# A change to a kernel

A Trainium2 kernel in raw Bass. Each change is traced through the code before it is run; then its result is given, and at the end why.

## The inputs

From the reference program:

~~~python
kernel_name = 'mk_xattn_seq_d2_seqx_r2_2a613f'
~~~

The reference program's inputs, by name, type and shape:

~~~text
x: float32 [2, 2048, 512]
ctx_1024: float32 [2, 77, 512]
mask_BxSxS2_ik0: int32 [2, 2048, 77]
L0_xattn_Wq: float32 [512, 512]
L0_xattn_bq: float32 [512]
L0_xattn_Wk: float32 [512, 512]
L0_xattn_bk: float32 [512]
L0_xattn_Wv: float32 [512, 512]
L0_xattn_bv: float32 [512]
L1_xattn_W_qkv: float32 [1536, 512]
L1_xattn_b_qkv: float32 [1536]
L1_xattn_W_o: float32 [512, 512]
L1_xattn_b_o: float32 [512]
L1_xattn_ln_gamma: float32 [512]
L1_xattn_ln_beta: float32 [512]
~~~

## The kernel

This version passes the check below. Parts that the changes do not touch are left out, as marked.

~~~python
from contextlib import ExitStack
import concourse.bass as bass
from concourse import mybir
F32 = mybir.dt.float32
F32R = mybir.dt.float32r
I32 = mybir.dt.int32
ALU = mybir.AluOpType
ACT = mybir.ActivationFunctionType
AX_X = mybir.AxisListType.X
BATCH, SEQ, DIM, KEYS = 2, 2048, 512, 77
HEADS = 16
HEAD_DIM = DIM // HEADS
P = 128
CH = DIM // P
GROUP_HEADS = P // HEAD_DIM
TILES = 4
BLOCK = TILES * P
BLOCKS = BATCH * SEQ // BLOCK
UNITS = BLOCKS * CH
GCOLS = GROUP_HEADS * KEYS
KC = GROUP_HEADS
TAIL = P - KEYS
REST = KEYS - TAIL
BROWS = REST + KEYS
QUERY = OUTPUT = 3 * CH + 2
NEG = -1000000000.0
LN_EPS = 1e-05
SCALE = 1.0 / float(HEAD_DIM) ** 0.5
TURN = 2 * CH
OUT_END = {0: (0, 2, 5, 8), 1: (8, 14, 19, 24), 2: (24, 28, 35, 42), 3: (42, 46, 51, 56)}
OUT_AT = {1: (0, 14, 18, 22), 2: (22, 28, 36, 42), 3: (42, 44, 51, 56)}
STEPS = UNITS + 2
WARM = 8
SPLIT = P - KEYS
CHUNKS = 3
CHUNK = ((0, P), (P, 3 * KEYS), (3 * KEYS, GCOLS))
SHIFT = 2 * KEYS - P
SHIFTED = SHIFT + KEYS
LAST = BLOCKS - 1
def xattn_kernel(nc, xT, x, mask, ctxT, w0k, w0q, w0v, w1q, w1k, w1v, w1o, cols, rows, out):
    with ExitStack() as ctx:
        def sb(name, shape, dt=F32, stack=ctx):
            return stack.enter_context(nc.sbuf_tensor(name, shape, dt))
        def sem(name):
            return ctx.enter_context(nc.semaphore(name))
        with ExitStack() as prep:
            raw1 = sb("raw1", [P, CH, DIM], F32, prep)
            raw3 = sb("raw3", [P, CH, DIM], F32, prep)
            ctxT_sb = sb("ctxT_sb", [P, CH, BATCH * KEYS], F32, prep)
            v1T = sb("v1T", [P, CH, BATCH * KEYS], F32, prep)
            rest = sb("rest", [KEYS, BATCH, DIM], F32R, prep)
            v0T = sb("v0T", [P, CH, BATCH * KEYS], F32, prep)
            v0o = sb("v0o", [KEYS, BATCH, DIM], F32, prep)
            k0T = sb("k0T", [P, CH, BATCH * KEYS], F32, prep)
            raw0 = sb("raw0", [P, CH, DIM], F32, prep)
            bq0_wide = sb("bq0_wide", [P, CH, P], F32, prep)
            bo_sb = sb("bo_sb", [P, DIM], F32, prep)
            before_y = 4 * CH * BLOCK + KC * BLOCK + 2 * TILES * GCOLS
            taken = 3 * CH * DIM + 2 * BATCH * DIM + 4 * CH * BATCH * KEYS + CH * P + DIM
            sb("unused", [P, before_y - taken], F32, prep)
            raw2 = sb("raw2", [P, CH, DIM], F32, prep)
        ct_h = sb("ct_h", [P, 2, CH, BLOCK], F32R)
        ct_l = sb("ct_l", [P, 2, CH, BLOCK], F32R)
        pt = sb("pt", [P, CHUNKS, BLOCK])
        pt_1 = sb("pt_1", [KEYS, BLOCK])
        prob = sb("prob", [P, 2, TILES, GROUP_HEADS, KEYS])
        y = sb("y", [P, TILES, DIM])
        wq_h = sb("wq_h", [P, CH, DIM], F32R)
        wq_l = sb("wq_l", [P, CH, DIM], F32R)
        wo_h = sb("wo_h", [P, CH, DIM], F32R)
        wo_l = sb("wo_l", [P, CH, DIM], F32R)
        a0 = sb("a0", [P, CH, BATCH * KEYS])
        c0 = sb("c0", [P, BATCH * KEYS])
        u_a = sb("u_a", [P, BATCH, DIM], F32R)
        u_b = sb("u_b", [BROWS, BATCH, DIM], F32R)
        v0_a = sb("v0_a", [P, BATCH, DIM], F32R)
        v0_b = sb("v0_b", [BROWS, BATCH, DIM], F32R)
        k1T = sb("k1T", [P, CH, BATCH * KEYS])
        v1 = sb("v1", [KEYS, BATCH, DIM])
        v1_2 = sb("v1_2", [SHIFTED, BATCH, CH, HEAD_DIM])
        cols_sb = sb("cols_sb", [P, 6, CH])
        rows_sb = sb("rows_sb", [P, 2, DIM])
        bk1_scaled = sb("bk1_scaled", [P, CH])
# ... lines 84 to 110 left out
        ps_q = ctx.enter_context(nc.psum_tensor("ps_q", [P, 512], F32))
        ps_s = ctx.enter_context(nc.psum_tensor("ps_s", [P, GROUP_HEADS, 512], F32))
        ps_t = ctx.enter_context(nc.psum_tensor("ps_t", [P, 512], F32))
        ps_pv = ctx.enter_context(nc.psum_tensor("ps_pv", [P, 512], F32))
        ps_out = ctx.enter_context(nc.psum_tensor("ps_out", [P, 512], F32))
        bank = [ps_q, ps_s[:, 0], ps_s[:, 1], ps_s[:, 2], ps_s[:, 3], ps_t, ps_pv, ps_out]
        last_out = bank[1:5]
        ld_ctx, ld_cols, ld_rows = sem("ld_ctx"), sem("ld_cols"), sem("ld_rows")
        ld_w0k, ld_w0q = [sem(f"ld_w0k{c}") for c in range(CH)], [sem(f"ld_w0q{c}") for c in range(CH)]
        ld_w0v, ld_w1q = sem("ld_w0v"), sem("ld_w1q")
        ld_w1k, ld_w1v, ld_w1o = sem("ld_w1k"), sem("ld_w1v"), sem("ld_w1o")
        ld_xT, ld_mask, ld_bo = sem("ld_xT"), sem("ld_mask"), sem("ld_bo")
        ld_x = [sem(f"ld_x{t}") for t in range(TILES)]
        ld_last = sem("ld_last")
        u_copied, v0_copied = sem("u_copied"), sem("v0_copied")
        u_stacked, v0_stacked, p0_stacked = [sem("u_stacked0"), sem("u_stacked1")], sem("v0_stacked"), sem("p0_stacked")
        v1_zero, v1_moved, pt_moved = sem("v1_zero"), sem("v1_moved"), sem("pt_moved")
        stored = [sem(f"stored{t}") for t in range(TILES)]
        mm_k0T, mm_a0, mm_c0, mm_v0T = sem("mm_k0T"), sem("mm_a0"), sem("mm_c0"), sem("mm_v0T")
        mm_v0, mm_u, mm_k1T, mm_v1T, mm_v1 = sem("mm_v0"), sem("mm_u"), sem("mm_k1T"), sem("mm_v1T"), sem("mm_v1")
        k0T_ready, v0T_ready, k1T_ready, v1T_ready = sem("k0T_ready"), sem("v0T_ready"), sem("k1T_ready"), sem("v1T_ready")
        wq_h_ready, wo_h_ready, u_h_ready = sem("wq_h_ready"), sem("wo_h_ready"), sem("u_h_ready")
        bk1_ready = sem("bk1_ready")
        a0_ready, c0_ready, bq0_ready, u_ready, v0o_ready = sem("a0_ready"), sem("c0_ready"), sem("bq0_ready"), sem("u_ready"), sem("v0o_ready")
        v0_h_ready, v0_ready = sem("v0_h_ready"), sem("v0_ready")
        v1_ready, wo_ready = sem("v1_ready"), sem("wo_ready")
        wq_ready, wq_l_ready, warm_ready = sem("wq_ready"), sem("wq_l_ready"), sem("warm_ready")
        ident_zero, ident_ready, const_ready = sem("ident_zero"), sem("ident_ready"), sem("const_ready")
        q_done, s_done, t_done, pv_done, out_done = sem("q_done"), sem("s_done"), sem("t_done"), sem("pv_done"), sem("out_done")
        l0_done, p0t_done = sem("l0_done"), sem("p0t_done")
        q_ready, exp_done, pt_ready, cth_ready = sem("q_ready"), sem("exp_done"), sem("pt_ready"), sem("cth_ready")
# ... lines 142 to 153 left out
        def units(i, k):
            return TURN * i + k
        def chunks(i, k, c):
            return CHUNKS * units(i, k) + c
        def heads(i, k, h):
            return GROUP_HEADS * TURN * i + GROUP_HEADS * k + h
        def blocks(i, b):
            return 2 * i + b
        def wait(eng, semaphore, count):
            if not (type(count) is int and count <= 0):
                eng.wait_ge(semaphore, count)
        def unit_exists(i, k):
            return type(i) is not int or 0 <= k < UNITS
        def is_last(i, b):
            return type(i) is int and b == LAST
        def block_exists(i, b):
            return type(i) is not int or 0 <= b < BLOCKS
        def run(eng, step):
            for k in range(STEPS):
                step(0, k)
        def part3(a_h, a_l, b_h, b_l):
            return ((a_h, b_h), (a_l, b_h), (a_h, b_l))
        def f32(ap):
            return ap.bitcast(F32)
        def wide(ap, n):
            return ap.unsqueeze(2).to_broadcast([ap.shape[0], ap.shape[1], n])
        block = ctx.enter_context(nc.Block())
        @block.sync
        def _(sp):
            sp.dma_start(ctxT_sb[:], ctxT.rearrange("(c p) k -> p c k", p=P)).then_inc(ld_ctx, 16)
            for c in range(0, CH, 2):
                sp.dma_start(raw0[:, c], w0k.rearrange("(c p) e -> c p e", p=P)[c]).then_inc(ld_w0k[c], 16)
            for c in range(CH):
                sp.dma_start(raw1[:, c], w0q.rearrange("(c p) e -> c p e", p=P)[c]).then_inc(ld_w0q[c], 16)
            sp.dma_start(x_raw[:].rearrange("p c t -> p (c t)"), xT[0, 0]).then_inc(ld_xT, 16)
            sp.dma_start(mask_sb[:].rearrange("p t k -> p (t k)"), mask[0, 0]).then_inc(ld_mask, 16)
            sp.dma_start(raw3[:], w0v.rearrange("(c p) e -> p c e", p=P)).then_inc(ld_w0v, 16)
            sp.dma_start(raw2[:], w1q.rearrange("(c p) e -> p c e", p=P)).then_inc(ld_w1q, 16)
            sp.wait_ge(mm_k0T, CH)
            sp.dma_start(raw0[:], w1k.rearrange("(c p) e -> p c e", p=P)).then_inc(ld_w1k, 16)
            flat = rows.rearrange("(o n) -> o n", o=1)
            sp.dma_start(bo_sb[:], flat[:, 2 * DIM:3 * DIM].to_broadcast([P, DIM])).then_inc(ld_bo, 16)
            sp.wait_ge(mm_a0, CH)
            sp.dma_start(raw1[:], w1v.rearrange("(c p) e -> p c e", p=P)).then_inc(ld_w1v, 16)
            def next_x(i, b, first, last):
                if not block_exists(i, b + 1):
                    return
                j = i + (b + 1) // 2
                wait(sp, xl_ready, CH * blocks(i, b) + last)
                wait(sp, l0_done, blocks(i, b + 1))
                sp.dma_start(x_raw[:, first:last].rearrange("p c t -> p (c t)"),
                             xT[(b + 1) % 2, j, :, first * BLOCK:last * BLOCK]).then_inc(ld_xT, 16)
            def next_mask(i, b):
                if not block_exists(i, b + 1):
                    return
                j = i + (b + 1) // 2
                wait(sp, sel0_done, blocks(i, b + 1))
                sp.dma_start(mask_sb[:].rearrange("p t k -> p (t k)"), mask[(b + 1) % 2, j]).then_inc(ld_mask, 16)
            def load_rows(i, b, t):
                if not block_exists(i, b) or is_last(i, b):
                    return
                wait(sp, stored[t], 16 * blocks(i, b))
                sp.dma_start(y[:, t, :], x[b % 2, TILES * (i + b // 2) + t]).then_inc(ld_x[t], 16)
            def stored_rows(b, t):
                if b == LAST - 1 and t >= 2:
                    return last_beta_done, t - 1
                return beta_done, TILES * b + t + 1
            def store(i, b, t):
                if not block_exists(i, b):
                    return
                wait(sp, *stored_rows(b, t))
                sp.dma_start(out[b % 2, i + b // 2, t], y[:, t, :]).then_inc(stored[t], 16)
            def move(to, frm, done):
                sp.dma_start(f32(to), f32(frm)).then_inc(done, 16)
            def stack_weights(a, b, own, done, remaining, count):
                sp.wait_ge(remaining, count)
                move(a[KEYS:P, own], rest[0:TAIL, own], done)
                move(b[KEYS:BROWS, own], rest[TAIL:KEYS, own], done)
            def stack_probs(i, b):
                if not block_exists(i, b):
                    return
                wait(sp, p0h_ready, blocks(i, b) + 1)
                move(p0_a[KEYS:P, b % 2], p0_a[0:TAIL, b % 2], p0_stacked)
                move(p0_b[KEYS:BROWS, b % 2], p0_a[TAIL:KEYS, b % 2], p0_stacked)
            stack_weights(u_a, u_b, slice(0, 1), u_stacked[0], u_ready, 1)
            next_x(0, 0, 0, 2)
            next_x(0, 0, 2, CH)
            next_mask(0, 0)
            sp.dma_start(raw3[:], w1o.rearrange("(c p) e -> p c e", p=P)).then_inc(ld_w1o, 16)
            sp.dma_start(rows_sb[:].rearrange("p a d -> p (a d)"),
                         flat[:, 0:2 * DIM].to_broadcast([P, 2 * DIM])).then_inc(ld_rows, 16)
            stack_weights(v0_a, v0_b, slice(0, BATCH), v0_stacked, v0_ready, BATCH)
            sp.wait_ge(v1_ready, BATCH)
            by_heads = v1[:].rearrange("p b (g h d) -> p b g h d", h=GROUP_HEADS, d=HEAD_DIM)
            for v in range(BATCH):
                sp.dma_start(v1_2[SHIFT:SHIFTED, v], by_heads[:, v, :, 2]).then_inc(v1_moved, 16)
            def gather(i, k, c):
                if not unit_exists(i, k) or k == UNITS - 1:
                    return
                wait(sp, pt_ready, chunks(i, k, c) + 1)
                if c == 0:
                    sp.dma_start(pt_1[0:SPLIT], pt[KEYS:P, 0]).then_inc(pt_moved, 16)
                else:
                    sp.dma_start(pt_1[SPLIT:KEYS], pt[0:SHIFT, 1]).then_inc(pt_moved, 16)
            def step(i, k):
                g, b = k % CH, k // CH
                if g == 3:
                    next_x(i, b + 1, 2, CH)
                    next_mask(i, b + 1)
                gather(i, k - 1, 0)
                if g == 3:
                    stack_probs(i, b + 1)
                gather(i, k - 1, 1)
                if k == 1:
                    stack_weights(u_a, u_b, slice(1, 2), u_stacked[1], u_ready, 2)
                if k == 3:
                    sp.wait_ge(mm_u, BATCH)
                    sp.wait_ge(wq_ready, 2)
                    sp.wait_ge(wq_l_ready, 2)
                    load_rows(i, 0, 0)
                if g == 2:
                    next_x(i, b + 1, 0, 2)
                if g == 3:
                    store(i, b - 1, 0)
                if k == 4:
                    for t in range(1, TILES):
                        load_rows(i, 0, t)
                if g == 3 and b == LAST - 1:
                    sp.wait_ge(xl_ready, CH * BLOCKS)
                    sp.wait_ge(xh_ready, CH * BLOCKS)
                    last_x = x[LAST % 2, TILES * (LAST // 2):TILES * (LAST // 2 + 1)]
                    sp.dma_start(last_y[:], last_x.rearrange("t p d -> p t d")).then_inc(ld_last, 16)
                if g == 0:
                    store(i, b - 2, 1)
                if g == 1:
                    store(i, b - 2, 2)
                    store(i, b - 2, 3)
                if b > 1 and k < UNITS:
                    if g < 2:
                        load_rows(i, b - 1, g)
                    if g == 2:
                        load_rows(i, b - 1, 2)
                        load_rows(i, b - 1, 3)
# ... lines 297 to 304 left out
        def _(pool):
            def x_rest(i, b, c):
                if not block_exists(i, b):
                    return
                wait(pool, xh_ready, CH * blocks(i, b) + c + 1)
                nc.gpsimd.tensor_tensor(x_l[:, b % 2, c], x_raw[:, c], f32(x_h[:, b % 2, c]), ALU.subtract).then_inc(xl_ready, 1)
# ... lines 311 to 314 left out
            nc.gpsimd.memset(minus_half[:], -0.5).then_inc(const_ready, 1)
            nc.gpsimd.memset(v1_2[0:SHIFT], 0.0).then_inc(v1_zero, 1)
            for c in range(CH):
                x_rest(0, 0, c)
# ... lines 319 to 321 left out
            def wo_rest(c):
                pool.wait_ge(wo_h_ready, c + 1)
                nc.gpsimd.tensor_tensor(wo_l[:, c], raw3[:, c], f32(wo_h[:, c]), ALU.subtract).then_inc(wo_ready, 1)
            def scale_probs(i, k, h):
                if not unit_exists(i, k):
# ... lines 327 to 344 left out
            def last_root(n):
                pool.wait_ge(last_ve_done, n - 1)
                nc.gpsimd.tensor_tensor(last_rs[:, n - 2:n - 1], last_ve[:, n - 2:n - 1], minus_half[:, 0:1], ALU.pow).then_inc(last_rs_done, 1)
            def step(i, k):
                g, b = k % CH, k // CH
                if k == CH:
                    pool.wait_ge(ld_rows, 16)
                if g == 1 and k <= UNITS:
                    affine(i, b - 2, 3)
                scale_probs(i, k, 0)
                if g == 0 and k < UNITS:
                    root(i, b - 2, 1)
                if k == UNITS - 1:
                    last_root(2)
                scale_probs(i, k, 1)
                if g == 2:
                    x_rest(i, b + 1, 2)
                if g == 3:
                    affine(i, b - 1, 0)
                scale_probs(i, k, 2)
                if g == 1:
                    x_rest(i, b + 1, 0)
                if g == 2:
                    root(i, b - 1, 0)
                scale_probs(i, k, 3)
                if g == 0 and k < UNITS:
                    affine(i, b - 2, 2)
                if g == 1:
                    x_rest(i, b + 1, 1)
                if g == 2:
                    x_rest(i, b + 1, 3)
                if g == 3:
                    affine(i, b - 1, 1)
                if k == UNITS - 1:
                    last_root(3)
                if k == 0:
                    wo_rest(0)
                    wo_rest(1)
                    wo_rest(2)
                if k == 3:
                    wo_rest(3)
# ... lines 386 to 390 left out
        def _(act):
            act.dma_start(cols_sb[:].rearrange("p a c -> p (a c)"), cols).then_inc(ld_cols, 16)
            for c in range(1, CH, 2):
                act.dma_start(raw0[:, c], w0k.rearrange("(c p) e -> c p e", p=P)[c]).then_inc(ld_w0k[c], 16)
            def leave(banks, made, to, bias, ready, scale=1.0, first=0, last=CH):
                for c in range(first, last):
                    act.wait_ge(made, c // 2 + 1)
                    src = banks[c // 2][:, 0:2 * BATCH * KEYS].rearrange("p (e k) -> p e k", e=2)[:, c % 2]
                    nc.scalar.activation(to[:, c], src, ACT.Identity, bias=bias[:, c:c + 1], scale=scale).then_inc(ready, 1)
            def round_first_x():
                act.wait_ge(ld_xT, 16)
                for c in range(CH):
                    nc.scalar.activation(x_h[:, 0, c], x_raw[:, c], ACT.Copy).then_inc(xh_ready, 1)
            def exp0(i, b):
                if not block_exists(i, b):
                    return
                wait(act, sub0_done, blocks(i, b) + 1)
                nc.scalar.activation(m0[:], m0[:], ACT.Exp).then_inc(exp0_done, 1)
            def round_p0(i, b):
                if not block_exists(i, b):
                    return
                wait(act, p0t_done, blocks(i, b) + 1)
                nc.scalar.activation(p0_a[0:KEYS, b % 2], ps_pv[0:KEYS, :], ACT.Copy).then_inc(p0h_ready, 1)
            def round_q(i, k):
                if not unit_exists(i, k):
                    return
                wait(act, q_done, units(i, k) + 1)
                nc.scalar.activation(q[:, k % 2], ps_q[:], ACT.Identity,
                                     bias=cols_sb[:, 3, k % CH:k % CH + 1]).then_inc(q_ready, 1)
            act.wait_ge(ld_cols, 16)
            nc.scalar.activation(bk1_scaled[:], cols_sb[:, 4], ACT.Copy, scale=SCALE).then_inc(bk1_ready, 1)
            for c in range(CH):
                act.wait_ge(mm_k0T, c + 1)
                nc.scalar.activation(k0T[:, c], bank[1 + c][:, 0:BATCH * KEYS], ACT.Identity,
                                     bias=cols_sb[:, 1, c:c + 1]).then_inc(k0T_ready, 1)
            round_first_x()
            def round_wq(first, last):
                act.wait_ge(ld_w1q, 16)
                for c in range(first, last):
                    nc.scalar.activation(wq_h[:, c], raw2[:, c], ACT.Copy).then_inc(wq_h_ready, 1)
            def round_u(b):
                act.wait_ge(mm_u, b + 1)
                nc.scalar.activation(u_a[0:KEYS, b], bank[5 + 2 * b][0:KEYS, :], ACT.Copy).then_inc(u_h_ready, 1)
            round_wq(0, 2)
            leave(bank[3:5], mm_v0T, v0T, cols_sb[:, 2], v0T_ready, first=0, last=2)
            exp0(0, 0)
            round_wq(2, CH)
            leave(bank[3:5], mm_v0T, v0T, cols_sb[:, 2], v0T_ready, first=2, last=CH)
            round_u(0)
            round_p0(0, 0)
            act.wait_ge(p0h_ready, 1)
            act.dma_start(f32(p0_a[KEYS:P, 0]), f32(p0_a[0:TAIL, 0])).then_inc(p0_stacked, 16)
            act.dma_start(f32(p0_b[KEYS:BROWS, 0]), f32(p0_a[TAIL:KEYS, 0])).then_inc(p0_stacked, 16)
            act.wait_ge(bk1_ready, 1)
            leave(bank[1:3], mm_k1T, k1T, bk1_scaled, k1T_ready, scale=SCALE)
            round_q(0, 0)
            def exps(i, k, h):
                if not unit_exists(i, k):
                    return
                wait(act, max_done, heads(i, k, h) + 1)
                for t in range(TILES):
                    e = nc.scalar.activation(prob[:, k % 2, t, h], ps_s[:, h, t * KEYS:(t + 1) * KEYS], ACT.Exp, bias=mx[:, k % 2, h, t:t + 1])
                e.then_inc(exp_done, 1)
            def leave_pt(i, k, c):
                if not unit_exists(i, k):
                    return
                wait(act, t_done, chunks(i, k, c) + 1)
                if c == 0:
                    wait(act, pv_done, units(i, k))
                n = CHUNK[c][1] - CHUNK[c][0]
                nc.scalar.activation(pt[0:n, c], ps_t[0:n, :], ACT.Copy).then_inc(pt_ready, 1)
            def leave_last_pt(h):
                act.wait_ge(t_done, chunks(0, UNITS - 1, h) + 1)
                if h == 0:
                    act.wait_ge(pv_done, UNITS - 1)
                to = (pt[0:KEYS, 0], pt_1[:], pt[0:KEYS, 1], pt[0:KEYS, 2])[h]
                nc.scalar.activation(to, ps_t[0:KEYS, :], ACT.Copy).then_inc(pt_ready, 1)
            def transposed(i, k, h):
                if k == UNITS - 1:
                    leave_last_pt(h)
                elif h < CHUNKS:
                    leave_pt(i, k, h)
            def round_ct(i, k):
                if not unit_exists(i, k):
                    return
                wait(act, pv_done, units(i, k) + 1)
                nc.scalar.activation(ct_h[:, k // CH % 2, k % CH], ps_pv[:], ACT.Copy).then_inc(cth_ready, 1)
            def normalise(i, b, t):
                if not block_exists(i, b):
                    return
                wait(act, nb_done, 2 * blocks(i, b) + t // 2 + 1)
                nc.scalar.activation(y[:, t], y[:, t], ACT.Identity, bias=nb[:, t:t + 1],
                                     scale=rs[:, t:t + 1]).then_inc(z_done, 1)
            def step(i, k):
                g, b = k % CH, k // CH
                if k <= UNITS:
                    round_ct(i, k - 2)
                transposed(i, k - 1, 0)
                exps(i, k, 0)
                if g == 3:
                    round_p0(i, b + 1)
                transposed(i, k - 1, 1)
                exps(i, k, 1)
                if k == 0:
                    leave(bank[5:7], mm_v1T, v1T, cols_sb[:, 5], v1T_ready, first=0, last=2)
                transposed(i, k - 1, 2)
                exps(i, k, 2)
                if g == 3:
                    normalise(i, b - 1, 0)
                transposed(i, k - 1, 3)
                exps(i, k, 3)
                if k == 0:
                    leave(bank[5:7], mm_v1T, v1T, cols_sb[:, 5], v1T_ready, first=2, last=CH)
                if g == 1:
                    exp0(i, b + 1)
                if g == 3:
                    normalise(i, b - 1, 1)
                if k == UNITS:
                    round_ct(i, k - 1)
                if g == 0 and b < LAST:
                    normalise(i, b - 2, 2)
                if k == 0:
                    for v in range(BATCH):
                        act.wait_ge(mm_v1, v + 1)
                        nc.scalar.activation(v1[:, v], bank[5 + v][0:KEYS, :], ACT.Copy).then_inc(v1_ready, 1)
                    act.wait_ge(ld_w1o, 16)
                    for c in range(CH):
                        nc.scalar.activation(wo_h[:, c], raw3[:, c], ACT.Copy).then_inc(wo_h_ready, 1)
                if type(i) is int and k == 1:
                    round_u(1)
                round_q(i, k + 1)
                if g == 0 and b == LAST:
                    normalise(i, b - 2, 2)
                if g == 0 and k < UNITS:
                    normalise(i, b - 2, 3)
            run(act, step)
        @block.vector
        def _(dve):
            def round_x(i, b, first, last):
                if not block_exists(i, b):
                    return
# ... lines 532 to 543 left out
            def layer0_negative(i, b):
                if not block_exists(i, b):
                    return
                wait(dve, ld_mask, 16 * (blocks(i, b) + 1))
                nc.vector.tensor_scalar(n0[:], mask_sb[:], 0.0, NEG, ALU.is_equal, ALU.mult).then_inc(neg0_done, 1)
# ... lines 549 to 587 left out
            dve.wait_ge(ld_cols, 16)
            nc.vector.tensor_copy(bq0_wide[:], wide(cols_sb[:, 0], P)).then_inc(bq0_ready, 1)
            for c in range(CH):
                dve.wait_ge(mm_a0, c + 1)
                nc.vector.tensor_copy(a0[:, c], (bank[5:8] + bank[0:1])[c][:, 0:BATCH * KEYS]).then_inc(a0_ready, 1)
            dve.wait_ge(mm_c0, 1)
            nc.vector.tensor_copy(c0[:], bank[1][:, 0:BATCH * KEYS]).then_inc(c0_ready, 1)
            dve.wait_ge(c0_ready, 1)
            layer0_negative(0, 0)
            def wq_rest(c):
                dve.wait_ge(wq_h_ready, c + 1)
                nc.vector.tensor_tensor(wq_l[:, c], raw2[:, c], f32(wq_h[:, c]), ALU.subtract).then_inc(wq_ready, 1)
            def u_rest(b):
                dve.wait_ge(u_h_ready, b + 1)
                if b == 1:
                    dve.wait_ge(v0_stacked, 32)
                nc.vector.tensor_tensor(rest[:, b], bank[5 + 2 * b][0:KEYS, :], f32(u_a[0:KEYS, b]), ALU.subtract).then_inc(u_ready, 1)
            def u_again(b):
                nc.vector.tensor_copy(u_b[0:KEYS, b], f32(u_a[0:KEYS, b])).then_inc(u_copied, 1)
            def v0_leave(b):
                dve.wait_ge(mm_v0, b + 1)
                nc.vector.tensor_tensor(v0o[:, b], bank[3 + b][0:KEYS, :], bo_sb[0:KEYS], ALU.add).then_inc(v0o_ready, 1)
            layer0_leave(0, 0)
            layer0_mask(0, 0)
# ... lines 612 to 622 left out
            for v in range(BATCH):
                dve.wait_ge(v0o_ready, v + 1)
                nc.vector.tensor_copy(v0_a[0:KEYS, v], v0o[:, v]).then_inc(v0_h_ready, 1)
                nc.vector.tensor_copy(v0_b[0:KEYS, v], v0o[:, v]).then_inc(v0_copied, 1)
            for v in range(BATCH):
# ... lines 628 to 755 left out
            def last_residual(t):
                dve.wait_ge(last_open, t + 1)
                dve.wait_ge(ld_last, 16)
                nc.vector.tensor_tensor(last_out[t][:], last_out[t][:], last_y[:, t], ALU.add).then_inc(last_added, 1)
            def last_rows(n):
                return y[:, n] if n < TILES else last_out[n - TILES]
            def last_statistics(t):
                dve.wait_ge(out_done, TILES * LAST + t + 1)
                nc.vector.bn_stats(bn6[:, t], last_out[t][:]).then_inc(bn_done, 1)
            def last_moments(n):
                dve.wait_ge(bn_done, TILES * (LAST - 1) + n + 1)
                nc.vector.bn_aggr(last_mv[:, n - 2], bn6[:, n % TILES]).then_inc(last_mv_done, 1)
                dve.wait_ge(last_mv_done, n - 1)
                nc.vector.tensor_scalar(last_ve[:, n - 2:n - 1], last_mv[:, n - 2, 1:2], LN_EPS, None, ALU.add).then_inc(last_ve_done, 1)
            def last_gamma(n, done):
                to = (y if n < TILES else last_y)[:, n % TILES]
                nc.vector.scalar_tensor_tensor(out=to, in0=last_rows(n), scalar=last_mv[:, n - 2, 0:1],
                                               in1=rows_sb[:, 0], op0=ALU.subtract, op1=ALU.mult).then_inc(last_gamma_done, 1)
# ... lines 774 to 786 left out
        def _(pe):
            def project(banks, weights, moving, made, loaded, first=0, last=CH):
                for e in range(first, last):
                    if e % 2 == 0:
                        pe.wait_ge(loaded[e // 2], 16)
                    for c in range(CH):
                        mm = nc.tensor.matmul(banks[e // 2][:, (e % 2) * BATCH * KEYS:(e % 2 + 1) * BATCH * KEYS],
                                              weights[:, c, e * P:(e + 1) * P], moving[:, c],
                                              start=(c == 0), stop=(c == CH - 1))
                    if e % 2:
                        mm.then_inc(made, 1)
            def project_by_rows(banks, weights, moving, made, loaded, ready=None):
                for c in range(CH):
                    pe.wait_ge(loaded[c], 16)
                    if ready is not None:
                        pe.wait_ge(ready, c + 1)
                    for e in range(CH):
                        mm = nc.tensor.matmul(banks[e][:, 0:BATCH * KEYS], weights[:, c, e * P:(e + 1) * P], moving[:, c],
                                              start=(c == 0), stop=(c == CH - 1))
                        if c == CH - 1:
                            mm.then_inc(made, 1)
            def to_rows(to, src, b, made):
                for e in range(CH):
                    mm = nc.tensor.transpose(to[0:KEYS, e * P:(e + 1) * P], src[:, e, b * KEYS:(b + 1) * KEYS], ident[:])
                mm.then_inc(made, 1)
            def layer0(i, b):
                if not block_exists(i, b):
                    return
                wait(pe, ld_xT, 32 * blocks(i, b) + 16)
                wait(pe, add0_done, blocks(i, b))
                wait(pe, y_done, TILES * blocks(i, b - 2))
                for t in range(TILES):
                    for c in range(CH):
                        for r in range(0, P, HEAD_DIM):
                            mm = nc.tensor.matmul(ps_out[r:r + HEAD_DIM, t * KEYS:(t + 1) * KEYS],
                                                  x_raw[:, c, t * P + r:t * P + r + HEAD_DIM],
                                                  a0[:, c, b % 2 * KEYS:(b % 2 + 1) * KEYS],
                                                  start=(c == 0), stop=(c == CH - 1))
                mm.then_inc(l0_done, 1)
            def transpose0(i, b):
                if not block_exists(i, b):
                    return
                wait(pe, prob0_done, blocks(i, b) + 1)
                wait(pe, ctl_ready, CH * blocks(i, b) - 2)
                for t in range(TILES):
                    mm = nc.tensor.transpose(ps_pv[0:KEYS, t * P:(t + 1) * P], m0[:, t], ident[:])
                mm.then_inc(p0t_done, 1)
            def query(i, k, first, last):
                if not unit_exists(i, k):
                    return
                b, g = k // CH, k % CH
                own = slice(g * P, (g + 1) * P)
                if first == 0:
                    wait(pe, q_ready, units(i, k))
                for m in range(first, last):
                    if m < 2 * CH:
                        c = m // 2
                        if g == 0 and m % 2 == 0:
                            wait(pe, xh_ready, CH * blocks(i, b) + c + 1)
                        w, v = (wq_h, wq_l)[m % 2][:, c, own], x_h[:, b % 2, c]
                    elif m < 3 * CH:
                        c = m - 2 * CH
                        if g == 0:
                            wait(pe, xl_ready, CH * blocks(i, b) + c + 1)
                        w, v = wq_h[:, c, own], x_l[:, b % 2, c]
                    else:
                        if g == 0 and m == 3 * CH:
                            wait(pe, p0_stacked, 32 * (blocks(i, b) + 1))
                            wait(pe, p0l_ready, blocks(i, b) + 1)
                        w, v = ((u_a[:, b % 2, own], p0_a[:, b % 2]), (u_b[:, b % 2, own], p0_b[:, b % 2]))[m - 3 * CH]
                    mm = nc.tensor.matmul(ps_q[:], w, v, start=(m == 0), stop=(m == QUERY - 1))
                if last == QUERY:
                    mm.then_inc(q_done, 1)
            def scores(i, k):
                if not unit_exists(i, k):
                    return
                b, g = k // CH, k % CH
                wait(pe, q_ready, units(i, k) + 1)
                wait(pe, exp_done, heads(i, k, 0))
                for t in range(TILES):
                    for r in range(0, P, P // 2):
                        for h in range(GROUP_HEADS):
                            rows_of = slice(h * HEAD_DIM, (h + 1) * HEAD_DIM)
                            mm = nc.tensor.matmul(ps_s[r:r + P // 2, h, t * KEYS:(t + 1) * KEYS],
                                                  q[rows_of, k % 2, t * P + r:t * P + r + P // 2],
                                                  k1T[rows_of, g, b % 2 * KEYS:(b % 2 + 1) * KEYS], start=True, stop=True)
                mm.then_inc(s_done, 1)
            def transposes(i, k, c):
                if not unit_exists(i, k):
                    return
                wait(pe, prob_done, heads(i, k, c + 1) + 1)
                wait(pe, pt_ready, chunks(i, k, c))
                n = CHUNK[c][1] - CHUNK[c][0]
                for t in range(TILES):
                    cols_of = prob[:, k % 2, t].rearrange("p h k -> p (h k)")[:, CHUNK[c][0]:CHUNK[c][1]]
                    mm = nc.tensor.transpose(ps_t[0:n, t * P:(t + 1) * P], cols_of, ident[:])
                mm.then_inc(t_done, 1)
            def last_transposes(h):
                pe.wait_ge(prob_done, heads(0, UNITS - 1, h) + 1)
                pe.wait_ge(pt_ready, chunks(0, UNITS - 1, h))
                for t in range(TILES):
                    mm = nc.tensor.transpose(ps_t[0:KEYS, t * P:(t + 1) * P], prob[:, (UNITS - 1) % 2, t, h], ident[:])
                mm.then_inc(t_done, 1)
            def context(i, k):
                if not unit_exists(i, k):
                    return
                b, g = k // CH, k % CH
                wait(pe, ctl_ready, units(i, k))
                if g == 2 and block_exists(i, b + 1):
                    wait(pe, p0l_ready, blocks(i, b + 1) + 1)
                def values(h):
                    return v1[:, b % 2, g * P + h * HEAD_DIM:g * P + (h + 1) * HEAD_DIM]
                if k == 0:
                    pe.wait_ge(v1_zero, 1)
                    pe.wait_ge(v1_moved, 32)
                if k < UNITS - 1:
                    wait(pe, pt_ready, chunks(i, k, CHUNKS))
                    wait(pe, pt_moved, 32 * (units(i, k) + 1))
                    pairs = ((values(0), pt[0:KEYS, 0]), (values(1), pt_1[:]),
                             (v1_2[:, b % 2, g], pt[0:SHIFTED, 1]), (values(3), pt[0:KEYS, 2]))
                else:
                    wait(pe, pt_ready, chunks(i, k, GROUP_HEADS))
                    pairs = ((values(0), pt[0:KEYS, 0]), (values(1), pt_1[:]),
                             (values(2), pt[0:KEYS, 1]), (values(3), pt[0:KEYS, 2]))
                for h, (w, v) in enumerate(pairs):
                    mm = nc.tensor.matmul(ps_pv[h * HEAD_DIM:(h + 1) * HEAD_DIM, :], w, v, start=True, stop=True)
                mm.then_inc(pv_done, 1)
            def stacked_values(b, own):
                return (p0_a[:, b % 2, own], v0_a[:, b % 2]), (p0_b[:, b % 2, own], v0_b[:, b % 2])
            def output(i, b, first, last):
                if not block_exists(i, b) or is_last(i, b):
                    return
                for n in range(first, last):
# ... lines 920 to 933 left out
                    if m == OUTPUT - 1:
                        mm.then_inc(out_done, 1)
            def last_output(t, first, last):
                own = slice(t * P, (t + 1) * P)
                if first == 0:
                    wait(pe, exp_done, GROUP_HEADS * (UNITS - 1) + t + 1)
                else:
                    wait(pe, last_added, t + 1)
                    wait(pe, ctl_ready, CH * LAST + (last - 3) // 3 + 1)
                for m in range(first, last):
                    if m < 2:
# ... lines 945 to 949 left out
                if first == 0:
                    mm.then_inc(last_open, 1)
                if last == OUTPUT:
                    mm.then_inc(out_done, 1)
            def last_step():
                last_transposes(0)
# ... lines 956 to 979 left out
            for c in range(CH):
                mm = nc.tensor.matmul(bank[1][:, 0:BATCH * KEYS], bq0_wide[:, c], k0T[:, c], start=(c == 0), stop=(c == CH - 1))
            mm.then_inc(mm_c0, 1)
            pe.wait_ge(a0_ready, CH)
            layer0(0, 0)
            project(bank[3:5], raw3, ctxT_sb, mm_v0T, [ld_w0v, ld_w0v])
            pe.wait_ge(c0_ready, 1)
            def fold(b, first, last):
                for c in range(first, last):
                    mm = nc.tensor.matmul(bank[5 + 2 * b][0:KEYS, :], v0T[:, c, b * KEYS:(b + 1) * KEYS], raw2[:, c],
                                          start=(c == 0), stop=(c == CH - 1))
                if last == CH:
                    mm.then_inc(mm_u, 1)
            project(bank[1:3], raw0, ctxT_sb, mm_k1T, [ld_w1k, ld_w1k], 0, 1)
            pe.wait_ge(ld_w1q, 16)
            pe.wait_ge(v0T_ready, CH)
            fold(0, 0, CH)
            pe.wait_ge(ident_ready, 1)
            transpose0(0, 0)
            pe.wait_ge(wq_ready, 2)
            query(0, 0, 0, 4)
            pe.wait_ge(wq_l_ready, 2)
            query(0, 0, 4, 3 * CH)
            for v in range(BATCH):
                to_rows(bank[3 + v], v0T, v, mm_v0)
            project(bank[1:3], raw0, ctxT_sb, mm_k1T, [ld_w1k, ld_w1k], 1, CH)
            pe.wait_ge(u_stacked[0], 32)
            pe.wait_ge(u_copied, 1)
            query(0, 0, 3 * CH, QUERY)
            pe.wait_ge(u_ready, 1)
            project(bank[5:7], raw1, ctxT_sb, mm_v1T, [ld_w1v, ld_w1v], 0, 1)
            pe.wait_ge(k1T_ready, CH)
            pe.wait_ge(v0o_ready, BATCH)
            def step(i, k):
                g, b = k % CH, k // CH
                def part(n):
                    shares = OUT_END if b == LAST else OUT_AT
                    if g in shares:
                        output(i, b - 1, shares[g][n], shares[g][n + 1])
                if type(i) is int and k == CH - 1:
                    pe.wait_ge(u_stacked[1], 32)
                    pe.wait_ge(u_copied, 2)
                if type(i) is int and k == CH + 1:
                    pe.wait_ge(v0_stacked, 32)
                    pe.wait_ge(v0_copied, BATCH)
                    pe.wait_ge(wo_ready, CH)
                scores(i, k)
                if k == 0:
                    project(bank[5:7], raw1, ctxT_sb, mm_v1T, [ld_w1v, ld_w1v], 1, CH)
                    layer0(i, b + 1)
                    pe.wait_ge(v1T_ready, CH)
                    for v in range(BATCH):
                        to_rows(bank[5 + v], v1T, v, mm_v1)
                if type(i) is int and k == 1:
                    pe.wait_ge(v1_ready, BATCH)
                transposes(i, k - 1, 0)
                if g == 3:
                    part(0)
                    transpose0(i, b + 1)
                query(i, k + 1, 0, 5)
                transposes(i, k - 1, 1)
                if type(i) is int and k == 1:
                    pe.wait_ge(add0_done, 2)
                    fold(1, 0, 2)
                if g == 0:
                    part(0)
                    query(i, k + 1, 5, 10)
                elif g == 3:
                    part(1)
                else:
                    part(0)
                transposes(i, k - 1, 2)
                if g == 0:
                    part(1)
                    query(i, k + 1, 10, QUERY)
                else:
                    query(i, k + 1, 5, 10)
                if type(i) is int and k == 1:
                    fold(1, 2, CH)
                if g == 0:
                    part(2)
                    if k > 0:
                        layer0(i, b + 1)
                elif g == 3:
                    part(2)
                    query(i, k + 1, 10, QUERY)
                else:
                    query(i, k + 1, 10, QUERY)
                    part(1)
                    part(2)
                context(i, k - 1)
            for k in range(UNITS):
                step(0, k)
            last_step()
def kernel(**inputs):
# ... lines 1075 to 1077 left out
    def arr(name):
        return np.asarray(inputs[name])
# ... lines 1080 to 1095 left out
    aps = {n[3:]: nc.dram_tensor(n, a.shape, mybir.dt.from_np(a.dtype), kind="ExternalInput").ap() for n, a in arrays.items()}
    out = nc.dram_tensor("out_0", (BATCH, SEQ, DIM), F32, kind="ExternalOutput").ap()
# ... lines 1098 to 1102 left out
~~~

## The check

Each version is built for the chip and then run in the instruction-level simulator with its race detector on. The run must end, and the outputs must be finite and agree with the reference within bounds. A version can fail by a data race, a semaphore race, a deadlock, NaN or inf, wrong values, a read of memory that it has not written, or a refusal by the build. The simulator fills memory that was never written with NaN and refuses most reads of bytes that still belong to an earlier tile. The race detector takes semaphore waits and drains, with what follows from them, as order. Queue order serves between TensorE's matmuls and transposes, except in the row-tile case below; on another engine it does not order a compute instruction's write after an earlier compute instruction's read, whatever the distance. It also counts as data races, when nothing orders them, two engines on one PSUM bank and 32-partition quadrant, reads included; two matmuls from different row tiles of one tiling mode into one bank and quadrant; and two Pool instructions in which different Q7 cores both read or both write the same 16 partitions, the cores being counted from each operand's start partition. A wait on an engine's compute instruction covers its earlier compute instructions. Most reads of SBUF or PSUM bytes last written under another tensor's name are refused, padding included.

## Change 1, to the kernel above

~~~diff
--- before.py
+++ after.py
@@ -46,17 +46,15 @@
         with ExitStack() as prep:
             raw1 = sb("raw1", [P, CH, DIM], F32, prep)
             raw3 = sb("raw3", [P, CH, DIM], F32, prep)
-            ctxT_sb = sb("ctxT_sb", [P, CH, BATCH * KEYS], F32, prep)
-            v1T = sb("v1T", [P, CH, BATCH * KEYS], F32, prep)
+            v1T = sb("v1T", [P, BATCH, CH, KEYS], F32, prep)
             rest = sb("rest", [KEYS, BATCH, DIM], F32R, prep)
             v0T = sb("v0T", [P, CH, BATCH * KEYS], F32, prep)
             v0o = sb("v0o", [KEYS, BATCH, DIM], F32, prep)
             k0T = sb("k0T", [P, CH, BATCH * KEYS], F32, prep)
-            raw0 = sb("raw0", [P, CH, DIM], F32, prep)
             bq0_wide = sb("bq0_wide", [P, CH, P], F32, prep)
             bo_sb = sb("bo_sb", [P, DIM], F32, prep)
             before_y = 4 * CH * BLOCK + KC * BLOCK + 2 * TILES * GCOLS
-            taken = 3 * CH * DIM + 2 * BATCH * DIM + 4 * CH * BATCH * KEYS + CH * P + DIM
+            taken = 2 * CH * DIM + 2 * BATCH * DIM + 3 * CH * BATCH * KEYS + CH * P + DIM
             sb("unused", [P, before_y - taken], F32, prep)
             raw2 = sb("raw2", [P, CH, DIM], F32, prep)
         ct_h = sb("ct_h", [P, 2, CH, BLOCK], F32R)
@@ -65,6 +63,8 @@
         pt_1 = sb("pt_1", [KEYS, BLOCK])
         prob = sb("prob", [P, 2, TILES, GROUP_HEADS, KEYS])
         y = sb("y", [P, TILES, DIM])
+        ctxT_sb = sb("ctxT_sb", [P, CH, BATCH * KEYS])
+        raw0 = sb("raw0", [P, CH, DIM])
         wq_h = sb("wq_h", [P, CH, DIM], F32R)
         wq_l = sb("wq_l", [P, CH, DIM], F32R)
         wo_h = sb("wo_h", [P, CH, DIM], F32R)
@@ -124,7 +124,7 @@
         ld_last = sem("ld_last")
         u_copied, v0_copied = sem("u_copied"), sem("v0_copied")
         u_stacked, v0_stacked, p0_stacked = [sem("u_stacked0"), sem("u_stacked1")], sem("v0_stacked"), sem("p0_stacked")
-        v1_zero, v1_moved, pt_moved = sem("v1_zero"), sem("v1_moved"), sem("pt_moved")
+        v1_zero, v1_moved, pt_moved = sem("v1_zero"), [sem("v1_moved0"), sem("v1_moved1")], sem("pt_moved")
         stored = [sem(f"stored{t}") for t in range(TILES)]
         mm_k0T, mm_a0, mm_c0, mm_v0T = sem("mm_k0T"), sem("mm_a0"), sem("mm_c0"), sem("mm_v0T")
         mm_v0, mm_u, mm_k1T, mm_v1T, mm_v1 = sem("mm_v0"), sem("mm_u"), sem("mm_k1T"), sem("mm_v1T"), sem("mm_v1")
@@ -243,10 +243,11 @@
             sp.dma_start(rows_sb[:].rearrange("p a d -> p (a d)"),
                          flat[:, 0:2 * DIM].to_broadcast([P, 2 * DIM])).then_inc(ld_rows, 16)
             stack_weights(v0_a, v0_b, slice(0, BATCH), v0_stacked, v0_ready, BATCH)
-            sp.wait_ge(v1_ready, BATCH)
             by_heads = v1[:].rearrange("p b (g h d) -> p b g h d", h=GROUP_HEADS, d=HEAD_DIM)
-            for v in range(BATCH):
-                sp.dma_start(v1_2[SHIFT:SHIFTED, v], by_heads[:, v, :, 2]).then_inc(v1_moved, 16)
+            def move_values(v):
+                sp.wait_ge(v1_ready, v + 1)
+                sp.dma_start(v1_2[SHIFT:SHIFTED, v], by_heads[:, v, :, 2]).then_inc(v1_moved[v], 16)
+            move_values(0)
             def gather(i, k, c):
                 if not unit_exists(i, k) or k == UNITS - 1:
                     return
@@ -276,6 +277,7 @@
                 if g == 3:
                     store(i, b - 1, 0)
                 if k == 4:
+                    move_values(1)
                     for t in range(1, TILES):
                         load_rows(i, 0, t)
                 if g == 3 and b == LAST - 1:
@@ -397,6 +399,14 @@
                     act.wait_ge(made, c // 2 + 1)
                     src = banks[c // 2][:, 0:2 * BATCH * KEYS].rearrange("p (e k) -> p e k", e=2)[:, c % 2]
                     nc.scalar.activation(to[:, c], src, ACT.Identity, bias=bias[:, c:c + 1], scale=scale).then_inc(ready, 1)
+            def leave_one(src, made, to, bias, ready, v, scale=1.0):
+                act.wait_ge(made, v + 1)
+                for c in range(CH):
+                    left = nc.scalar.activation(to(c), src[:, c * KEYS:(c + 1) * KEYS], ACT.Identity, bias=bias[:, c:c + 1], scale=scale)
+                left.then_inc(ready, 1)
+            def leave_v1(v):
+                act.wait_ge(mm_v1, v + 1)
+                nc.scalar.activation(v1[:, v], (ps_pv, ps_out)[v][0:KEYS, :], ACT.Copy).then_inc(v1_ready, 1)
             def round_first_x():
                 act.wait_ge(ld_xT, 16)
                 for c in range(CH):
@@ -442,7 +452,7 @@
             act.dma_start(f32(p0_a[KEYS:P, 0]), f32(p0_a[0:TAIL, 0])).then_inc(p0_stacked, 16)
             act.dma_start(f32(p0_b[KEYS:BROWS, 0]), f32(p0_a[TAIL:KEYS, 0])).then_inc(p0_stacked, 16)
             act.wait_ge(bk1_ready, 1)
-            leave(bank[1:3], mm_k1T, k1T, bk1_scaled, k1T_ready, scale=SCALE)
+            leave_one(bank[1], mm_k1T, lambda c: k1T[:, c, 0:KEYS], bk1_scaled, k1T_ready, 0, scale=SCALE)
             round_q(0, 0)
             def exps(i, k, h):
                 if not unit_exists(i, k):
@@ -492,15 +502,17 @@
                 transposed(i, k - 1, 1)
                 exps(i, k, 1)
                 if k == 0:
-                    leave(bank[5:7], mm_v1T, v1T, cols_sb[:, 5], v1T_ready, first=0, last=2)
+                    leave_one(bank[5], mm_v1T, lambda c: v1T[:, 0, c], cols_sb[:, 5], v1T_ready, 0)
                 transposed(i, k - 1, 2)
                 exps(i, k, 2)
                 if g == 3:
                     normalise(i, b - 1, 0)
                 transposed(i, k - 1, 3)
                 exps(i, k, 3)
-                if k == 0:
-                    leave(bank[5:7], mm_v1T, v1T, cols_sb[:, 5], v1T_ready, first=2, last=CH)
+                if k == 2:
+                    leave_one(ps_out, mm_v1T, lambda c: v1T[:, 1, c], cols_sb[:, 5], v1T_ready, 1)
+                if k == 3:
+                    leave_v1(1)
                 if g == 1:
                     exp0(i, b + 1)
                 if g == 3:
@@ -510,15 +522,15 @@
                 if g == 0 and b < LAST:
                     normalise(i, b - 2, 2)
                 if k == 0:
-                    for v in range(BATCH):
-                        act.wait_ge(mm_v1, v + 1)
-                        nc.scalar.activation(v1[:, v], bank[5 + v][0:KEYS, :], ACT.Copy).then_inc(v1_ready, 1)
+                    leave_v1(0)
                     act.wait_ge(ld_w1o, 16)
                     for c in range(CH):
                         nc.scalar.activation(wo_h[:, c], raw3[:, c], ACT.Copy).then_inc(wo_h_ready, 1)
                 if type(i) is int and k == 1:
                     round_u(1)
                 round_q(i, k + 1)
+                if k == 3:
+                    leave_one(ps_out, mm_k1T, lambda c: k1T[:, c, KEYS:2 * KEYS], bk1_scaled, k1T_ready, 1, scale=SCALE)
                 if g == 0 and b == LAST:
                     normalise(i, b - 2, 2)
                 if g == 0 and k < UNITS:
@@ -805,6 +817,14 @@
                                               start=(c == 0), stop=(c == CH - 1))
                         if c == CH - 1:
                             mm.then_inc(made, 1)
+            def project_one(to, weights, v, made, loaded, first=0, last=CH):
+                pe.wait_ge(loaded, 16)
+                for e in range(first, last):
+                    for c in range(CH):
+                        mm = nc.tensor.matmul(to[:, e * KEYS:(e + 1) * KEYS], weights[:, c, e * P:(e + 1) * P],
+                                              ctxT_sb[:, c, v * KEYS:(v + 1) * KEYS], start=(c == 0), stop=(c == CH - 1))
+                if last == CH:
+                    mm.then_inc(made, 1)
             def to_rows(to, src, b, made):
                 for e in range(CH):
                     mm = nc.tensor.transpose(to[0:KEYS, e * P:(e + 1) * P], src[:, e, b * KEYS:(b + 1) * KEYS], ident[:])
@@ -815,6 +835,8 @@
                 wait(pe, ld_xT, 32 * blocks(i, b) + 16)
                 wait(pe, add0_done, blocks(i, b))
                 wait(pe, y_done, TILES * blocks(i, b - 2))
+                if b == 2:
+                    pe.wait_ge(k1T_ready, 2)
                 for t in range(TILES):
                     for c in range(CH):
                         for r in range(0, P, HEAD_DIM):
@@ -863,6 +885,8 @@
                 b, g = k // CH, k % CH
                 wait(pe, q_ready, units(i, k) + 1)
                 wait(pe, exp_done, heads(i, k, 0))
+                if k == CH:
+                    pe.wait_ge(k1T_ready, 2)
                 for t in range(TILES):
                     for r in range(0, P, P // 2):
                         for h in range(GROUP_HEADS):
@@ -898,7 +922,9 @@
                     return v1[:, b % 2, g * P + h * HEAD_DIM:g * P + (h + 1) * HEAD_DIM]
                 if k == 0:
                     pe.wait_ge(v1_zero, 1)
-                    pe.wait_ge(v1_moved, 32)
+                    pe.wait_ge(v1_moved[0], 16)
+                if k == CH:
+                    pe.wait_ge(v1_moved[1], 16)
                 if k < UNITS - 1:
                     wait(pe, pt_ready, chunks(i, k, CHUNKS))
                     wait(pe, pt_moved, 32 * (units(i, k) + 1))
@@ -990,7 +1016,7 @@
                                           start=(c == 0), stop=(c == CH - 1))
                 if last == CH:
                     mm.then_inc(mm_u, 1)
-            project(bank[1:3], raw0, ctxT_sb, mm_k1T, [ld_w1k, ld_w1k], 0, 1)
+            project_one(bank[1], raw0, 0, mm_k1T, ld_w1k, 0, 3)
             pe.wait_ge(ld_w1q, 16)
             pe.wait_ge(v0T_ready, CH)
             fold(0, 0, CH)
@@ -1002,13 +1028,13 @@
             query(0, 0, 4, 3 * CH)
             for v in range(BATCH):
                 to_rows(bank[3 + v], v0T, v, mm_v0)
-            project(bank[1:3], raw0, ctxT_sb, mm_k1T, [ld_w1k, ld_w1k], 1, CH)
+            project_one(bank[1], raw0, 0, mm_k1T, ld_w1k, 3, CH)
             pe.wait_ge(u_stacked[0], 32)
             pe.wait_ge(u_copied, 1)
             query(0, 0, 3 * CH, QUERY)
             pe.wait_ge(u_ready, 1)
-            project(bank[5:7], raw1, ctxT_sb, mm_v1T, [ld_w1v, ld_w1v], 0, 1)
-            pe.wait_ge(k1T_ready, CH)
+            project_one(bank[5], raw1, 0, mm_v1T, ld_w1v, 0, 2)
+            pe.wait_ge(k1T_ready, 1)
             pe.wait_ge(v0o_ready, BATCH)
             def step(i, k):
                 g, b = k % CH, k // CH
@@ -1025,17 +1051,22 @@
                     pe.wait_ge(wo_ready, CH)
                 scores(i, k)
                 if k == 0:
-                    project(bank[5:7], raw1, ctxT_sb, mm_v1T, [ld_w1v, ld_w1v], 1, CH)
+                    project_one(bank[5], raw1, 0, mm_v1T, ld_w1v, 2, CH)
                     layer0(i, b + 1)
-                    pe.wait_ge(v1T_ready, CH)
-                    for v in range(BATCH):
-                        to_rows(bank[5 + v], v1T, v, mm_v1)
+                    pe.wait_ge(v1T_ready, 1)
+                    to_rows(ps_pv, v1T[:, 0], 0, mm_v1)
                 if type(i) is int and k == 1:
-                    pe.wait_ge(v1_ready, BATCH)
+                    pe.wait_ge(v1_ready, 1)
                 transposes(i, k - 1, 0)
+                if k == 2:
+                    pe.wait_ge(u_ready, BATCH)
+                    project_one(ps_out, raw1, 1, mm_v1T, ld_w1v)
                 if g == 3:
                     part(0)
                     transpose0(i, b + 1)
+                if k == 3:
+                    pe.wait_ge(v1T_ready, 2)
+                    to_rows(ps_out, v1T[:, 1], 0, mm_v1)
                 query(i, k + 1, 0, 5)
                 transposes(i, k - 1, 1)
                 if type(i) is int and k == 1:
@@ -1062,6 +1093,9 @@
                         layer0(i, b + 1)
                 elif g == 3:
                     part(2)
+                    if k == 3:
+                        pe.wait_ge(v1_ready, BATCH)
+                        project_one(ps_out, raw0, 1, mm_k1T, ld_w1k)
                     query(i, k + 1, 10, QUERY)
                 else:
                     query(i, k + 1, 10, QUERY)
~~~

### Trace

1. The hunks, in order.
 - Prep: `ctxT_sb` and `raw0` leave the aliased region, `v1T` becomes `[P, BATCH, CH, KEYS]`, and `taken` changes.
 - SBUF: `ctxT_sb` and `raw0` reappear as separate tensors after `y`.
 - Semaphores: `v1_moved` becomes a list of two.
 - SP: `move_values(0)` runs before the loop, `move_values(1)` at k == 4.
 - ACT: `leave_one` and `leave_v1` are added. The k1T, v1T and v1 evictions are split by batch over steps 0, 2 and 3.
 - PE: `project_one` is added. `layer0` (b == 2), `scores` (k == CH) and `context` (k == 0 and CH) get waits. Batch 1 of v1T, v1 and k1T is computed at steps 2 and 3 in `ps_out`.

2. Does the prep sum still place `raw2` under `y`? In 4-byte words, `before_y` is 4\*4\*512 + 4\*512 + 2\*4\*308 = 8192 + 2048 + 2464 = 12704. The prep tensors are now:
 - `raw1` 0..2048 and `raw3` 2048..4096
 - `v1T` 4096..4712 and `rest` 4712..5736
 - `v0T` 5736..6352 and `v0o` 6352..7376
 - `k0T` 7376..7992, `bq0_wide` 7992..8504 and `bo_sb` 8504..9016

 `taken` = 4096 + 2048 + 1848 + 512 + 512 = 9016, which agrees, so `raw2` is at 12704..14752.
 The tensors allocated after the prep stack closes are `ct_h` 0..4096, `ct_l` 4096..8192, `pt` 8192..9728, `pt_1` 9728..10240, `prob` 10240..12704 and `y` 12704..14752. `y` lies on `raw2`, as intended.

3. Space. Permanent growth is 616 + 2048 words, or 10656 bytes per partition. The visible tensors come to about 33.4k words, or 134 KB, against roughly 208 KiB usable. The tensors on lines 84 to 110 are not shown, so the total cannot be formed. The printed lines give no build refusal.

4. Batch 0 of k1T. `project_one(bank[1], raw0, 0, mm_k1T, ld_w1k, 0, 3)` and then `3, CH` write columns 0..308 of one bank. Only the last call increments `mm_k1T`. ACT's `leave_one(bank[1], ...)` waits for 1, does four evictions and increments `k1T_ready` once on the last. PE waits `k1T_ready` 1. Each e starts its own columns with `start=True` and finishes all c before the next e, so clearing the bank's bits loses no open sum. This closes.

5. Batch 0 of v1T and v1. The two calls into `bank[5]` end with `mm_v1T` = 1. ACT writes `v1T[:, 0, c]` and sets `v1T_ready` to 1. PE then does `to_rows(ps_pv, v1T[:, 0], 0, mm_v1)`. The slice is `[P, CH, KEYS]`, so `src[:, e, 0:KEYS]` is right.
 Could `ps_pv` still be in use by layer 0's transposed probabilities? `query(0, 0, 3 * CH, QUERY)` waited for `p0_stacked` 32 and `p0l_ready` 1 before this on PE, so the eviction is done. `leave_v1(0)` reads `ps_pv` and raises `v1_ready` to 1, which PE awaits at k == 1 before `context(0, 0)` writes that bank.

6. `ps_out` before batch 1. `fold(1, ...)` at k == 1 writes bank 5 + 2 = 7, which is `ps_out`. `u_rest(1)` and `round_u(1)` read it. At k == 2 PE waits `u_ready` BATCH, and `u_rest(1)` waited for `u_h_ready` 2, so both readers are finished. The PSUM side closes.

7. Which SBUF does that k == 2 projection read? `project_one(ps_out, raw1, 1, mm_v1T, ld_w1v)` reads `weights[:, c, e * P:(e + 1) * P]` for c = 0..3, so all of `raw1`, words 0..2048. Those words are `ct_h[:, 0]`, since slot 0 covers 0..2048. Has ACT begun to write `ct_h` by then?

8. ACT step 2 begins with `round_ct(i, k - 2)`, which is `round_ct(0, 0)`: `wait(act, pv_done, 1)`, then `ct_h[:, 0, 0]` is written from `ps_pv`. That is words 0..512, exactly `raw1[:, 0]`. PE raises `pv_done` to 1 in `context(i, k - 1)` at the end of PE step 1, so the write is permitted before PE's step 2 starts. In the old code `raw1` was last read at step 0, long before this.

9. Does any wait order that write against the new read? First, could the read be forced ahead of the write? `round_ct(0, 0)` needs only `pv_done` 1, which comes from a PE instruction earlier than the projection. ACT's preceding work in step 1 needs nothing from PE step 2. So no wait puts the read first.

10. Could the write be forced ahead of the read? PE's waits between `context(0, 0)` and the projection are these:
 - `scores(0, 2)`: `q_ready` 3, set by `round_q(0, 2)` at the end of ACT step 1, and `exp_done` 8, set by unit 1's exps in ACT step 1.
 - `transposes(0, 1, 0)`: `prob_done` 4 + 1 + 1 = 6, for unit 1's probabilities, and `pt_ready` 3, for unit 0's three chunks in ACT step 1.
 - `u_ready` 2, which rests on `round_u(1)` in ACT step 1.

 All precede `round_ct(0, 0)` on ACT. None covers it, so the two accesses are unordered.

11. What would the numbers be? ACT needs one 512-column activation after `pv_done`. PE has 32 score matmuls and four transposes before reaching `raw1`. The write most likely lands first, and PE would then read `ct_h` bytes as weights. The overlap is thus both a race and probably a read of bytes written under another name.

12. The neighbouring alias is `v1T[:, 1]`, words 4404..4712. `ct_l[:, 0, 0]` is 4096..4608, so they overlap in 4404..4608. ACT writes `v1T[:, 1]` at the end of its step 2, and PE reads it at step 3. The writer of `ct_l` is in `ct_rest`, whose lines are left out. The same kind of collision is likely for unit 0, but step 10 does not need it.

13. Remaining places.
 - At k == 3, `to_rows(ps_out, ...)` waits `v1T_ready` 2, and the k1T projection waits `v1_ready` 2, so `ps_out` is evicted each time.
 - `layer0` with b == 2 and `scores` at k == CH wait `k1T_ready` 2.
 - ACT's step 2 and step 3 waits need only PE work that precedes PE's own matching waits, so no cycle appears.
 - `v1_moved[v]` has one DMA and one wait for 16 each.
 - `raw0` and `ctxT_sb` now alias nothing.

14. Forecast. The earliest fault is PE's read of `raw1` at step 2 against ACT's write of `ct_h[:, 0, 0]` at its step 2. The missing order holds on every schedule, while the foreign-bytes reading depends on which access comes first. The Trainium skill's overview page says engines run in parallel and synchronise only through semaphores, and that unsynchronised access to the same memory is a hazard. The expected first report is a data race, with a refused read of another tensor's bytes as the nearest alternative.

Verdict before the run: it fails with a data race (chance of passing: 4 in 100).

### Result

The version failed with a data race.

~~~text
RaceCondition: Single-core race (core 0)
READ(raw1) without proper synchronization with prior op WRITE(ct_h) which is Activation instruction #79, but this READ is only synchronized with Activation instructions through #78.
Prior Instruction I-1013 : ACT Activation wait:S[pv_done]>=1 out=[dt.float32r@ct_h_set:[[4096, 128], [1, 512]]] in=[dt.float32@ps_pv_set:[[512, 128], [1, 512]], 0, 1, 0] func=ActivationFunctionType.Copy  update:S[cth_ready]++1
Current Instruction I-3979 :  PE Matmult wait:S[ld_w1v]>=16 out=[dt.float32@ps_out_set:[[512, 128], [1, 77]]] in=[dt.float32@ctxT_sb_set+77:[[616, 128], [1, 77]], dt.float32@raw1_set:[[2048, 128], [1, 128]]] start_tensor_calc=True stop_tensor_calc=False tile_size=(128, 128) tile_position=(0, 0) 
~~~

## Trying a fix

Steps 7 to 10 found this fault. PE's I-3979 is the step 2 projection of `raw1`; Activation's I-1013 is `round_ct(0, 0)`, allowed by `pv_done` 1 and #79, while PE has synchronised only through #78. Step 12's `v1T[:, 1]` needs moving too.

~~~diff
--- before.py
+++ after.py
@@ -45,11 +45,11 @@
             return ctx.enter_context(nc.semaphore(name))
         with ExitStack() as prep:
+            v0o = sb("v0o", [KEYS, BATCH, DIM], F32, prep)
+            v1T = sb("v1T", [P, BATCH, CH, KEYS], F32, prep)
+            raw3 = sb("raw3", [P, CH, DIM], F32, prep)
+            k0T = sb("k0T", [P, CH, BATCH * KEYS], F32, prep)
+            v0T = sb("v0T", [P, CH, BATCH * KEYS], F32, prep)
+            rest = sb("rest", [KEYS, BATCH, DIM], F32R, prep)
             raw1 = sb("raw1", [P, CH, DIM], F32, prep)
-            raw3 = sb("raw3", [P, CH, DIM], F32, prep)
-            v1T = sb("v1T", [P, BATCH, CH, KEYS], F32, prep)
-            rest = sb("rest", [KEYS, BATCH, DIM], F32R, prep)
-            v0T = sb("v0T", [P, CH, BATCH * KEYS], F32, prep)
-            v0o = sb("v0o", [KEYS, BATCH, DIM], F32, prep)
-            k0T = sb("k0T", [P, CH, BATCH * KEYS], F32, prep)
             bq0_wide = sb("bq0_wide", [P, CH, P], F32, prep)
             bo_sb = sb("bo_sb", [P, DIM], F32, prep)
~~~

The total stays 9016 words. `raw1` moves to 5944..7992, under `ct_l` of units 3 to 7; `v1T` moves to 1024..1640, under `ct_h` of units 2 and 3. Their last PE reads precede `context(0, 3)` and `context(0, 2)`. `v0o`, `raw3`, `v0T` and `k0T` also meet new writers, but `pt_moved`, `xl_ready` and PE order cover their readers. The risk is a reader in the left-out lines or a second hidden fault. Chance of passing: 82 in 100.

The patched version passed the check.

The run confirms that the layout passes, though not on a chip. The patch cures the fault: the `raw1` read and the `v1T[:, 1]` read now precede the PE increments that allow the first writes over them. For `raw1`, and for the other buffers that moved, this rests partly on left-out lines, among them the writer of `ct_l`; the passing run is what bears them out. The patch adds no wait and no words and gives up nothing of the change. A wait for `mm_v1T` 2 before `round_ct(0, 0)` would also order the `raw1` pair, but it was not run, and whether it closes a cycle depends on left-out lines. Moving `v1T` was not tested alone.

## Why change 1 failed

The rule comes from the message and the check: between engines only waits and drains, with what follows from them, count as order. In the passing kernel the last read of `raw1` was at PE step 0, ahead of `context(0, 0)`, so `pv_done` ordered it before the first write of `ct_h`.

A chip could be harmed, because the read can take rounded context values as weights. The Trainium skill's overview page calls unsynchronised access to the same memory a real hazard.

The trace in hindsight. The trace reached the real cause. Steps 7 to 10 decided it, and they hold. Step 1 is loose: it puts the split evictions in steps 0, 2 and 3, but batch 0 of k1T is evicted before the loop. Step 10's list leaves out the projection's own wait for `ld_w1v` 16, which orders nothing against ACT's write. Step 11's guess that the write lands first fits the write being named as the prior operation, but its foreign-bytes refusal was not what the run reported. Step 12's suspicion of `v1T[:, 1]` rests on a writer of `ct_l` whose lines are not printed, and no run tested it: the failing run stopped at `raw1`, and the patched version takes `v1T` off `ct_l`. Step 3 left the total space open; both versions were built and simulated, and the patched one takes no more space.

To carry over. When a change moves a read of a temporary buffer to a later step, and another tensor reuses that buffer's bytes, find the first write through the other name and the semaphore it waits on. Then check that waits or drains still put the moved read before that write, as they do when the read is a compute instruction and the increment that releases the write is on a later compute instruction of the same engine.
